# Token mixing, differential attention and an 8-bit quantised gated feed-forward layer

A Trainium2 kernel in raw Bass, and a series of changes to it. Each change is traced through the code, then its result is given.

The kernel runs one layer over 16 batches of 256 tokens, with a separate instruction stream per engine and semaphores placed by hand. A setup block loads and prepares weights, masks and identities. A batch loop then overlaps the token mixing of one batch with the attention of earlier ones, with `xts`, `xns`, `qst` and `kst` held in two halves by batch parity. The feed-forward part works on 8 chunks of 512 tokens: the vector engine quantises, the tensor engine multiplies into PSUM, the scalar engine applies Silu, and `hid` is kept in SBUF. The down projection quantises `hid` chunk by chunk into two halves of `hq`, scales PSUM into two halves of `ob`, adds the residual on GpSimd and stores from SP, ordered by `D["hq_ready"]`, `D["done"]`, `D["scaled"]`, `D["out_ready"]` and `s_outp`.

## The inputs

The reference program's inputs, by name, type and shape:

~~~text
x: float32 [16, 64, 256, 4]
L0_tok_Wq_w: float32 [64, 64]
L0_tok_Wq_b: float32 [64]
L0_tok_Wk_w: float32 [64, 64]
L0_tok_Wk_b: float32 [64]
L0_tok_Wv_w: float32 [64, 64]
L0_tok_Wv_b: float32 [64]
L0_tok_w_bias: float32 [256, 256]
L0_tok_out_w: float32 [256, 256]
L0_tok_out_b: float32 [256]
L0_tok_ln_g: float32 [256]
L0_tok_ln_b: float32 [256]
L0_tok_local_mask: bool [256, 256]
L0_attn_Wq: float32 [256, 256]
L0_attn_Wk: float32 [256, 256]
L0_attn_Wv: float32 [256, 256]
L0_attn_norm_w: float32 [8, 32]
L0_attn_Wo: float32 [256, 256]
L0_attn_bo: float32 [256]
L0_attn_diff_weight: float32 []
L0_ffn_clip_x: float32 [1]
L0_ffn_clip_down: float32 [1]
L0_ffn_w_gate: float32 [704, 256]
L0_ffn_w_up: float32 [704, 256]
L0_ffn_w_down: float32 [256, 704]
~~~

## The kernel

This version passes the check below. Parts that the changes do not touch are left out, as marked.

~~~python
from contextlib import ExitStack
import concourse.bass as bass
from concourse import mybir
ALU = mybir.AluOpType
ACT = mybir.ActivationFunctionType
AX = mybir.AxisListType
F32 = mybir.dt.float32
BF16 = mybir.dt.bfloat16
U8 = mybir.dt.uint8
I32 = mybir.dt.int32
RMAX = bass.bass_isa.ReduceOp.max
P = 128
NB = 16
L = 256
E = 256
NT = L // P
NK = E // P
NH = 8
DH = E // NH
FH = DH // 2
HG = P // DH
NG = NH // HG
SLOTS = 2 * HG
UNITS = 8
I = 704
NI = (I + P - 1) // P
ROWS = [min(P, I - P * t) for t in range(NI)]
CH = 512
NC = NB * L // CH
TT = CH // P
EPS = 1e-5
EPS_RMS = 1.1920928955078125e-07
QMAX = 127.0
MAGIC = 12582912.0
PAIRS = [[(3, 1, 3), (1, 1, 2), (0, 1, 1)],
         [(0, 2, 3), (1, 2, 2), (5, 1, 1)]]
NPAIR = 6
SROWS = NPAIR * FH
KROWS = SROWS + 2
def slot(g, j):
    return j * NG + g
# ... lines 42 to 49 left out
    def value(self, n):
        return n if self.k is None else self.k * self.per + n
def at(b, per, off):
    k, c = b
    v = per * c + off
    assert v >= 0, (b, per, off)
    return v if k is None else k * (2 * per) + v
# ... lines 57 to 60 left out
def back(b, d):
    return (b[0], b[1] - d)
def some(b):
    return b[0] is not None or 0 <= b[1] < NB
def idx(b):
    k, c = b
    return c if k is None else k * 2 + c
FIRST, LAST = 3, 14
TAIL = 3
MAXES = {2: (0, 3), 3: (3, 6), 4: (6, 8), 5: (8, 11), 6: (11, 14), 7: (14, 16)}
QKVS = {5: (0, 2), 6: (2, 4)}
# ... lines 72 to 84 left out
def last_of(plan, s, what):
    return [n for n, w, _, _ in plan[s] if w == what][-1]
def schedule(eng, tick, chain=None, links=0):
    ring = Count()
    def peeled(first, end):
        for t in range(first, end):
            tick((None, t), ring_fills((None, t), ring), ring)
# ... lines 92 to 113 left out
def build(nc, xt, xn, wa, ba, ob, wbt, maskt, outw, lng, lnb, wq, wk, wv, wo, nw, bo, dwt,
          clipx, clipd, wg, wu, wd, out):
    scr = nc.dram_tensor("split_scratch", [2, 2, P, NPAIR, NG * L], BF16, kind="Internal").ap()
    with ExitStack() as keep:
        def sem(name):
            return keep.enter_context(nc.semaphore(name))
        def kept(name, shape, dt=F32):
            return keep.enter_context(nc.sbuf_tensor(name, shape, dt))
# ... lines 122 to 135 left out
        S = {n: sem(n) for n in """k_exp q_exp ekv_ready numden_done y_ready yT_done yT_copied out_done
# ... lines 137 to 142 left out
        s_passed = sem("passed")
        def stand(eng):
            eng.sem_inc(s_passed, 1)
        s_mrow = [[sem(f"maxrow_loaded_g{g}_{p}") for p in range(2)] for g in range(NG)]
        s_xt = [sem("xt_loaded0"), sem("xt_loaded1")]
        s_xn = [sem("xn_loaded0"), sem("xn_loaded1")]
        with ExitStack() as work:
            def sb(name, shape, dt=F32):
                return work.enter_context(nc.sbuf_tensor(name, shape, dt))
            def ps(name, shape, dt=F32):
                return work.enter_context(nc.psum_tensor(name, shape, dt))
            was = sb("was", [P, 384])
            bas = sb("bas", [P, 384])
            obb = sb("obb", [P, E])
            ewt = sb("ewt", [P, NT, L])
            msk = sb("msk", [P, NT, L // 4], I32)
            ows = sb("ows", [P, NK, E])
            gbb = sb("gbb", [P, 2, E])
            wqs = sb("wqs", [P, NK, E])
            wks = sb("wks", [P, NK, E])
            wvs = sb("wvs", [P, NK, E])
            wos = sb("wos", [P, NK, E])
            nws = sb("nws", [P, NK])
            bob = sb("bob", [P, E])
            dwb = sb("dwb", [P, 3])
            expo = sb("expo", [P, NT])
            ones = sb("ones", [P, DH])
            xts = sb("xts", [P, 2, NK, L])
            xns = sb("xns", [P, 2, NT, E])
            kvq = sb("kvq", [P, 3, NT, E])
            ekv = sb("ekv", [P, NT, 2 * E])
# ... lines 174 to 203 left out
            with ExitStack() as setup, nc.Block() as block:
                def sb2(name, shape, dt=F32):
                    return setup.enter_context(nc.sbuf_tensor(name, shape, dt))
# ... lines 207 to 215 left out
                qt = setup.enter_context(nc.psum_tensor("qt", [P, 4, 1024], BF16))
                sdt = sb2("sdt", [P, NK, P])
                onesp = sb2("onesp", [P, P])
                sdp = setup.enter_context(nc.psum_tensor("sdp", [P, 512], F32))
# ... lines 220 to 238 left out
                def _(sp):
                    def rows(w):
                        return w.rearrange("(k p) e -> p k e", p=P)
                    def every(v, n):
                        return bass.AP(v.tensor, v.offset, [[0, P], [1, n]])
                    sp.dma_start(raw[2], rows(wd)).then_inc(s_wf, 16)
                    for n, w in ((0, wg), (1, wu)):
                        sp.dma_start(raw[n][:, 0:NI - 1, :], rows(w[0:P * (NI - 1), :])).then_inc(s_wf, 16)
                        sp.dma_start(raw[n][0:ROWS[-1], NI - 1, :], w[P * (NI - 1):I, :]).then_inc(s_wf, 16)
                    sp.dma_start(was[:], wa).then_inc(s_w, 16)
                    sp.dma_start(bas[:], every(ba, 384)).then_inc(s_w, 16)
                    sp.dma_start(ewt[:], rows(wbt)).then_inc(s_w, 16)
                    sp.dma_start(msk[:], rows(maskt)).then_inc(s_w, 16)
                    sp.dma_start(obb[:], every(ob, E)).then_inc(s_w, 16)
                    sp.dma_start(ows[:], rows(outw)).then_inc(s_w, 16)
                    sp.dma_start(gbb[:, 0, :], every(lng, E)).then_inc(s_w, 16)
                    sp.dma_start(gbb[:, 1, :], every(lnb, E)).then_inc(s_w, 16)
                    sp.dma_start(wqs[:], rows(wq)).then_inc(s_w, 16)
                    sp.dma_start(wks[:], rows(wk)).then_inc(s_w, 16)
                    sp.dma_start(wvs[:], rows(wv)).then_inc(s_w, 16)
                    sp.dma_start(wos[:], rows(wo)).then_inc(s_w, 16)
                    sp.dma_start(nws[:], nw.rearrange("k p -> p k"),
                                 allow_slow_non_contiguous=True).then_inc(s_w, 16)
                    sp.dma_start(bob[:], every(bo, E)).then_inc(s_w, 16)
                    sp.dma_start(dwb[:, 0:1], every(dwt, 1)).then_inc(s_w, 16)
                @block.gpsimd
                def _(pool):
                    nc.gpsimd.memset(ident[:], 0.0).then_inc(s_id, 1)
                    nc.gpsimd.memset(identh[:], 0.0).then_inc(s_id, 1)
                    pool.wait_ge(s_id, 2)
                    for m in (ident, identh):
                        nc.gpsimd.affine_select(out=m[:], in_=m[:], compare_op=ALU.not_equal, fill=1.0,
                                                base=0, pattern=[[-1, P]],
                                                channel_multiplier=1).then_inc(s_id, 1)
                    pool.wait_ge(s_id, 4)
                    nc.gpsimd.memset(kst[SROWS:KROWS, :, :, :].rearrange("p a s q -> p (a s q)"), 1.0).then_inc(s_id, 1)
                    pool.wait_ge(s_id, 5)
                    nc.gpsimd.memset(onesp[:], 1.0).then_inc(s_id, 1)
                @block.scalar
                def _(act):
                    act.wait_ge(s_ew, 1)
                    nc.scalar.activation(ewt[:], ewt[:], ACT.Exp).then_inc(s_set, 1)
                @block.vector
                def _(ve):
                    done = [0]
                    def link(ins):
                        done[0] += 1
                        ins.then_inc(s_sv, 1)
                        ve.wait_ge(s_sv, done[0])
                    nc.vector.memset(ones[:], 1.0)
                    nc.vector.memset(expo[:], -0.5)
                    ve.wait_ge(s_wf, 16 * 5)
                    for n in range(3):
                        for t in range(NK if n == 2 else NI):
                            r = P if n == 2 else ROWS[t]
                            last = nc.vector.tensor_reduce(wmax[0:r, n, t:t + 1], raw[n][0:r, t, :], AX.X,
# ... lines 295 to 315 left out
                    for n in range(3):
                        for t in range(NK if n == 2 else NI):
                            r = P if n == 2 else ROWS[t]
                            last = nc.vector.tensor_scalar(raw[n][0:r, t, :], raw[n][0:r, t, :],
                                                           MAGIC - QMAX - 1.0, MAGIC + QMAX, ALU.max, ALU.min)
                    link(last)
                    for n in range(3):
                        for t in range(NK if n == 2 else NI):
                            r = P if n == 2 else ROWS[t]
                            last = nc.vector.tensor_scalar(quoted[n][0:r, t, :], raw[n][0:r, t, :],
                                                           MAGIC, None, ALU.subtract)
                    last.then_inc(s_wq, 1)
                    ve.wait_ge(s_id, 4)
                    for k in range(NK):
                        last = nc.vector.tensor_scalar(sdt[:, k, :], ident[:], swd[:, k:k + 1], None, ALU.mult)
                    last.then_inc(s_sd, 1)
                    ve.wait_ge(s_w, 16 * 15)
                    nc.vector.tensor_tensor(ewt[:], ewt[:], msk[:].bitcast(U8), ALU.mult).then_inc(s_ew, 1)
                    nc.vector.tensor_scalar(dwb[:, 1:2], dwb[:, 0:1], -1.0, None, ALU.mult)
                    link(nc.vector.tensor_scalar(dwb[:, 2:3], dwb[:, 0:1], -1.0, 1.0, ALU.mult, ALU.add))
                    for k in range(NK):
                        nc.vector.tensor_scalar(wos[:, k, :], wos[:, k, :], nws[:, k:k + 1], dwb[:, 2:3],
                                                ALU.mult, ALU.mult)
                    link(nc.vector.tensor_scalar(bob[:], bob[:], dwb[:, 2:3], None, ALU.mult))
                    for n, (_, _, cols, dst) in enumerate(turns):
                        ve.wait_ge(s_wt, n + 1)
                        rows = P if n < 2 * NI * NK else cols
                        width = ROWS[(n // NK) % NI] if n < 2 * NI * NK else P
                        nc.vector.tensor_copy(dst, qt[0:rows, n % 4, 0:width]).then_inc(s_wc, 1)
                    ve.wait_ge(s_sp, 1)
                    nc.vector.tensor_copy(sdb[:], sdp[:, 0:E]).then_inc(s_set, 1)
                @block.tensor
                def _(pe):
                    pe.wait_ge(s_id, 6)
                    pe.wait_ge(s_wq, 1)
                    for n, (src, rows, cols, dst) in enumerate(turns):
                        if n >= 4:
                            pe.wait_ge(s_wc, n - 3)
                        nc.tensor.transpose(qt[0:cols, n % 4, 0:rows], src, identh[0:rows, 0:rows]).then_inc(s_wt, 1)
                    pe.wait_ge(s_sd, 1)
                    for k in range(NK):
                        last = nc.tensor.matmul(sdp[:, k * P:(k + 1) * P], onesp[:], sdt[:, k, :],
                                                start=True, stop=True)
                    last.then_inc(s_sp, 1)
# ... lines 360 to 363 left out
            with nc.Block() as block:
                @block.sync
                def _(sp):
                    def load_x(b):
                        par = b[1] % 2
                        if some(back(b, 2)):
                            sp.wait_ge(S["k_exp"], at(back(b, 2), 1, 1))
                            sp.wait_ge(S["h0_ready"], at(back(b, 2), 1, 1))
                            stand(sp)
                        sp.dma_start(xts[:, par], xt[bass.ds(idx(b), 1)].rearrange("o (k p) l -> p (o k) l", p=P)
                                     ).then_inc(s_xt[par], 16)
                        sp.dma_start(xns[:, par], xn[bass.ds(idx(b), 1)].rearrange("o (k p) l -> p (o k) l", p=P)
                                     ).then_inc(s_xn[par], 16)
                    def restack(b):
                        par = b[1] % 2
                        for side in range(2):
                            for part, ready in enumerate(("qk_high", "qk_middle", "qk_split")):
                                first, step, n = PAIRS[side][part]
                                sp.wait_ge(S[ready], at(b, 2, side + 1))
                                sp.dma_start(scr[par, side, :, first:first + step * (n - 1) + 1:step, :],
                                             spl[:, side, part, :].unsqueeze(1).broadcast_to([P, n, NG * L])
                                             ).then_inc(S["scratch_written"], 16)
                        sp.wait_ge(S["scratch_written"], at(b, 96, 96))
                        stand(sp)
                        if some(back(b, 2)):
                            sp.wait_ge(S["scores_done"], at(back(b, 2), 16, 16))
                        for side, dst in ((0, qst), (1, kst)):
                            sp.dma_start(dst[0:SROWS, par].rearrange("r (j g) q -> r j (g q)", g=NG),
                                         scr[par, side].rearrange("(j f) n q -> (f n) j q", f=FH)
                                         ).then_inc(s_stack[par], 16)
                    def max_row(b, g):
                        par = b[1] % 2
                        for part in range(2):
                            sp.dma_start(qst[SROWS + part:SROWS + part + 1, par, g:NG * SLOTS:NG, :],
                                         mrow[0:SLOTS, g, part, :]).then_inc(s_mrow[g][par], 16)
                    def tick(t, plan, ring):
                        bg, b2 = back(t, 1), back(t, 2)
                        if some(back(t, -1)):
                            load_x(back(t, -1))
                        if some(b2):
                            sp.wait_ge(S["ring_drained"], ring.value(last_of(plan, 0, "turn")) + 1)
                            max_row(b2, 1)
                        if some(bg):
                            restack(bg)
                        if some(bg):
                            sp.wait_ge(S["ring_drained"], ring.value(last_of(plan, 5, "turn")) + 1)
                            max_row(bg, 0)
                    schedule(sp, tick)
                @block.tensor
                def _(pe):
                    def mm(o, a, b, start=True, stop=True):
                        return nc.tensor.matmul(o, a, b, start=start, stop=stop)
                    def turn(o, a):
                        return nc.tensor.transpose(o, a, ident[:])
# ... lines 418 to 560 left out
                def _(act):
                    def tick(t, plan, ring):
                        bn, b1, bg, b2, b3 = back(t, -1), t, back(t, 1), back(t, 2), back(t, 3)
                        for s in range(8):
                            if some(b2):
                                for half in range(2):
                                    act.wait_ge(S["scores_done"], at(b2, 16, 2 * s + half + 1))
                                    if half == 0 and (b2[0] is not None or 8 * b2[1] + s - 1 > 0):
                                        act.wait_ge(S["av_done"], at(b2, 8, s - 1))
                                    nc.scalar.activation(pr[:, s % 2, 2 * half:2 * half + 2, :], ex[:, half, :],
                                                         ACT.Exp, scale=float(FH) ** -0.5
                                                         ).then_inc(S["exp_done"], 1)
                            if s == 1 and some(b1):
                                act.wait_ge(S["yT_done"], at(b1, 1, 1))
                                if some(bg):
                                    act.wait_ge(S["out_done"], at(bg, 1, 1))
                                nc.scalar.activation(yt[:], gen[:, 0, :], ACT.Copy).then_inc(S["yT_copied"], 1)
                            if s == 1 and some(bg):
                                act.wait_ge(S["v_done"], at(bg, 1, 1))
                                if some(b3):
                                    act.wait_ge(S["av_done"], at(b3, 8, 8))
                                nc.scalar.activation(vs[:, bg[1] % 2], gen[:, 1, :], ACT.Copy
                                                     ).then_inc(S["v_copied"], 1)
                            if s == 2 and some(b3):
                                act.wait_ge(S["oT_done"], at(b3, 1, 1))
                                if some(back(b3, 1)):
                                    act.wait_ge(S["meansq_read"], at(back(b3, 1), 1, 1))
                                for i in range(NT):
                                    nc.scalar.activation(junk[:, i, :], gen[:, 1, i * E:(i + 1) * E], ACT.Square,
                                                         scale=float(E) ** -0.5, accum_out=sq[:, i:i + 1]
                                                         ).then_inc(S["squared"], 1)
                            if s == 6 and some(b1):
                                act.wait_ge(S["x1T_done"], at(b1, 1, 1))
                                nc.scalar.activation(x1t[:], gen[:, 0, :], ACT.Copy).then_inc(S["x1T_copied"], 1)
                            if s == 6 and some(b3):
                                act.wait_ge(S["x2T_done"], at(b3, 1, 1))
                                nc.scalar.activation(x2t[:, :, bass.ds(idx(b3) * L, L)], gen[:, 1, :], ACT.Copy
                                                     ).then_inc(S["x2T_copied"], 1)
                            if s == 7 and some(bn):
                                act.wait_ge(S["ring_drained"], ring.value(last_of(plan, 6, "qkv")) + 1)
                                if some(b1):
                                    act.wait_ge(S["numden_done"], at(b1, 1, 1))
                                    act.wait_ge(S["y_ready"], at(b1, 1, 1))
                                nc.scalar.activation(ekv[:, :, E:2 * E], kvq[:, 0], ACT.Exp).then_inc(S["k_exp"], 1)
                                nc.scalar.activation(eq[:], kvq[:, 2], ACT.Exp, scale=-1.0).then_inc(S["q_exp"], 1)
                            if s == 7 and some(b1):
                                for side in range(2):
                                    act.wait_ge(S["qk_done"], at(b1, 2, side + 1))
                                    if side == 0 and some(bg):
                                        act.wait_ge(S["scratch_written"], at(bg, 96, 96))
                                    nc.scalar.activation(spl[:, side, 0, :], gen[:, side, :], ACT.Copy
                                                         ).then_inc(S["qk_high"], 1)
                    schedule(act, tick)
                @block.vector
                def _(ve):
                    chain = Count()
                    def link(ins):
                        n = chain.take()
                        ins.then_inc(S["vector_chain"], 1)
                        ve.wait_ge(S["vector_chain"], chain.value(n) + 1)
# ... lines 621 to 660 left out
                    def combine(b, g):
# ... lines 662 to 668 left out
                        nc.vector.scalar_tensor_tensor(ot[:, g, :], tt[:, L:2 * L], dwb[:, 1:2], tt[:, 0:L],
                                                       ALU.mult, ALU.add).then_inc(S["combined"], 1)
                    def tick(t, plan, ring):
                        b1, bg, b2, b3 = t, back(t, 1), back(t, 2), back(t, 3)
                        if some(b3):
                            h3 = hall[:, bass.ds(idx(b3), 1)].rearrange("p o t e -> p (o t) e")
                        for s in range(8):
# ... lines 676 to 730 left out
                            if s == 7 and some(b1):
                                for side in range(2):
# ... lines 733 to 735 left out
                                    nc.vector.tensor_tensor(rest[:, side, :], gen[:, side, :], spl[:, side, 0, :],
                                                            ALU.subtract).then_inc(S["qk_rest"], 1)
                    schedule(ve, tick, chain, 2 + 3 * 2 + NG * 4 + NG)
                @block.gpsimd
                def _(pool):
                    def power(dst, src, s):
                        nc.gpsimd.tensor_tensor(dst, src, expo[:], ALU.pow).then_inc(s, 1)
                    def every(v):
                        return v.unsqueeze(1).broadcast_to([P, NT, E])
                    def tick(t, plan, ring):
                        bn, b1, b3 = back(t, -1), t, back(t, 3)
                        if some(b1):
                            par = b1[1] % 2
                            pool.wait_ge(s_xn[par], atp(b1, 16))
                            nc.gpsimd.tensor_tensor(xns[:, par], xns[:, par], every(obb[:]), ALU.add
                                                    ).then_inc(S["xnb_ready"], 1)
                            pool.wait_ge(S["ln_stats"], at(b1, 1, 1))
                            power(rst[:, 0, :], var[:, 0, :], S["ln_rstd"])
                        if some(b3):
                            pool.wait_ge(S["squared"], at(b3, 2, 2))
                            stand(pool)
                            nc.gpsimd.tensor_scalar(vre[:], sq[:], 1.0, EPS_RMS, ALU.mult, ALU.add
                                                    ).then_inc(S["meansq_read"], 1)
                            pool.wait_ge(S["meansq_read"], at(b3, 1, 1))
                            if some(back(b3, 1)):
                                pool.wait_ge(S["h2_ready"], at(back(b3, 1), 1, 1))
                            power(rms[:], vre[:], S["rms_ready"])
                        if some(b1):
                            pool.wait_ge(S["xhat_ready"], at(b1, 1, 1))
                            nc.gpsimd.tensor_tensor(h1[:], hw[:], every(gbb[:, 0, :]), ALU.mult
                                                    ).then_inc(S["h1_scaled"], 1)
                            pool.wait_ge(S["h1_scaled"], at(b1, 1, 1))
                            nc.gpsimd.tensor_tensor(h1[:], h1[:], every(gbb[:, 1, :]), ALU.add
                                                    ).then_inc(S["h1_ready"], 1)
                        if some(b3):
                            pool.wait_ge(S["ln3_stats"], at(b3, 1, 1))
                            power(rst[:, 2, :], var[:, 2, :], S["ln3_rstd"])
                        if some(b1):
                            pool.wait_ge(S["ln2_stats"], at(b1, 1, 1))
                            power(rst[:, 1, :], var[:, 1, :], S["ln2_rstd"])
                            nc.gpsimd.tensor_tensor(hall[:, bass.ds(idx(b1), 1)].rearrange("p o t e -> p (o t) e"),
                                                    h1[:], every(bob[:]), ALU.add).then_inc(S["h1_kept"], 1)
                            pool.wait_ge(S["x1_ready"], at(b1, 1, 1))
                        if some(bn):
                            pool.wait_ge(S["k_exp"], at(bn, 1, 1))
                            nc.gpsimd.tensor_tensor(ekv[:, :, 0:E], kvq[:, 1], ekv[:, :, E:2 * E], ALU.mult
                                                    ).then_inc(S["ekv_ready"], 1)
                        if some(b1):
                            for side in range(2):
                                pool.wait_ge(S["qk_rest"], at(b1, 2, side + 1))
                                stand(pool)
                                nc.gpsimd.tensor_scalar(spl[:, side, 1, :], rest[:, side, :], 1.0, 0.0, ALU.mult,
                                                        ALU.add).then_inc(S["qk_middle"], 1)
                                pool.wait_ge(S["qk_middle"], at(b1, 2, side + 1))
                                nc.gpsimd.tensor_tensor(spl[:, side, 2, :], rest[:, side, :], spl[:, side, 1, :],
                                                        ALU.subtract).then_inc(S["qk_split"], 1)
                    schedule(pool, tick)
        with ExitStack() as ffn:
            def sb(name, shape, dt=F32):
                return ffn.enter_context(nc.sbuf_tensor(name, shape, dt))
# ... lines 796 to 810 left out
            gup = ffn.enter_context(nc.psum_tensor("gup", [P, 3, 2, 512], F32))
            F = {n: sem("ffn_" + n) for n in """clip_loaded clip_exp constants top_ready top_spread scale_ready
                x_magic xq_clamped xq_ready gate_done up_done silu_done hid_ready hid_max chain""".split()}
            def ntile(c, t):
                return c * NI + t
            def chunks(eng, chunk):
                chunk(0, True)
                with eng.Fori(1, NC) as c:
                    chunk(c, False)
            with nc.Block() as block:
                @block.sync
                def _(sp):
                    for j, c in enumerate((clipx, clipd)):
                        sp.dma_start(clip[:, j:j + 1], bass.AP(c.tensor, c.offset, [[0, P], [1, 1]])
                                     ).then_inc(F["clip_loaded"], 16)
                @block.gpsimd
                def _(pool):
                    nc.gpsimd.memset(magic[:], MAGIC).then_inc(F["constants"], 1)
                    pool.wait_ge(F["constants"], 1)
                    nc.gpsimd.memset(hid[ROWS[-1]:P, NI - 1, :], 0.0).then_inc(F["constants"], 1)
                    pool.wait_ge(F["constants"], 2)
                    for j in range(2):
                        pool.wait_ge(F["top_ready"], j + 1)
                        nc.gpsimd.partition_all_reduce(top[:, j, 1:2], top[:, j, 0:1], P, RMAX
                                                       ).then_inc(F["top_spread"], 1)
                @block.scalar
                def _(act):
                    act.wait_ge(F["clip_loaded"], 32)
                    nc.scalar.activation(sig[:], clip[:], ACT.Exp, scale=-1.0).then_inc(F["clip_exp"], 1)
                    act.wait_ge(F["scale_ready"], 1)
                    act.wait_ge(F["constants"], 2)
                    def magic_of(c):
                        v = x2t[:, :, bass.ds(c * CH, CH)]
                        nc.scalar.activation(v, v, ACT.Identity, bias=magic[:], scale=inv[:, 0:1]
                                             ).then_inc(F["x_magic"], 1)
                    def chunk(c, first, more=True):
                        if more:
                            magic_of(c + 1)
                        for t in range(NI):
                            r = ROWS[t]
                            act.wait_ge(F["gate_done"], ntile(c, t) + 1)
                            if not first or t >= 3:
                                act.wait_ge(F["hid_ready"], ntile(c, t) - 2)
                            nc.scalar.activation(sil[0:r, t % 3, :], gup[0:r, t % 3, 0, :], ACT.Silu,
                                                 scale=sga[0:r, 0, t:t + 1]).then_inc(F["silu_done"], 1)
                    magic_of(0)
                    chunk(0, True)
                    with act.Fori(1, NC - 1) as c:
                        chunk(c, False)
                    chunk(NC - 1, False, False)
                @block.vector
                def _(ve):
                    done = [0]
                    def link(ins):
                        done[0] += 1
                        ins.then_inc(F["chain"], 1)
                        ve.wait_ge(F["chain"], done[0])
                    def scale_of(j):
                        ve.wait_ge(F["top_spread"], j + 1)
                        link(nc.vector.tensor_scalar(scl[:, j:j + 1], top[:, j, 1:2], sig[:, j:j + 1],
                                                     1.0 / QMAX, ALU.mult, ALU.mult))
                        link(nc.vector.reciprocal(inv[:, j:j + 1], scl[:, j:j + 1]))
                    link(nc.vector.tensor_reduce(top[:, 0, 0:1], amx[:], AX.X, ALU.max))
                    nc.vector.sem_inc(F["top_ready"], 1)
                    ve.wait_ge(F["clip_exp"], 1)
                    link(nc.vector.tensor_scalar(sig[:], sig[:], 1.0, None, ALU.add))
                    link(nc.vector.reciprocal(sig[:], sig[:]))
                    scale_of(0)
                    for n in range(2):
                        for t in range(NI):
                            r = ROWS[t]
                            last = nc.vector.tensor_scalar(sga[0:r, n, t:t + 1], sgu[0:r, n, t:t + 1],
                                                           scl[0:r, 0:1], None, ALU.mult)
                    last.then_inc(F["scale_ready"], 1)
                    def quantise(c):
                        v = x2t[:, :, bass.ds(c * CH, CH)]
                        ve.wait_ge(F["x_magic"], c + 1)
                        nc.vector.tensor_scalar(v, v, MAGIC - QMAX - 1.0, MAGIC + QMAX, ALU.max, ALU.min
                                                ).then_inc(F["xq_clamped"], 1)
                        ve.wait_ge(F["xq_clamped"], c + 1)
                        nc.vector.tensor_scalar(xq[:, :, bass.ds(c * CH, CH)], v, MAGIC, None, ALU.subtract
                                                ).then_inc(F["xq_ready"], 1)
                    def chunk(c, more=True):
                        if more:
                            quantise(c + 1)
                        for t in range(NI):
                            r = ROWS[t]
                            ve.wait_ge(F["up_done"], ntile(c, t) + 1)
                            ve.wait_ge(F["silu_done"], ntile(c, t) + 1)
                            nc.vector.scalar_tensor_tensor(hid[0:r, t, bass.ds(c * CH, CH)], gup[0:r, t % 3, 1, :],
                                                           sga[0:r, 1, t:t + 1], sil[0:r, t % 3, :],
                                                           ALU.mult, ALU.mult).then_inc(F["hid_ready"], 1)
                        ve.wait_ge(F["hid_ready"], ntile(c, NI))
                        nc.vector.tensor_reduce(hmx[:, bass.ds(c, 1)], hid[:, :, bass.ds(c * CH, CH)], AX.XY, ALU.max,
                                                apply_absolute_value=True).then_inc(F["hid_max"], 1)
                    ve.wait_ge(F["constants"], 2)
                    quantise(0)
                    with ve.Fori(0, NC - 1) as c:
                        chunk(c)
                    chunk(NC - 1, False)
                    ve.wait_ge(F["hid_max"], NC)
                    link(nc.vector.tensor_reduce(top[:, 1, 0:1], hmx[:], AX.X, ALU.max))
                    nc.vector.sem_inc(F["top_ready"], 1)
                    scale_of(1)
                    nc.vector.tensor_scalar(sda[:], sdb[:], scl[:, 1:2], None, ALU.mult).then_inc(F["scale_ready"], 1)
                @block.tensor
                def _(pe):
                    def chunk(c, first):
                        pe.wait_ge(F["xq_ready"], c + 1)
                        for t in range(NI):
                            r = ROWS[t]
                            for n, w, used, s in ((0, wgt, "silu_done", "gate_done"), (1, wut, "hid_ready", "up_done")):
                                if not first or t >= 3:
                                    pe.wait_ge(F[used], ntile(c, t) - 2)
                                    stand(pe)
                                for k in range(NK):
                                    last = nc.tensor.matmul(gup[0:r, t % 3, n, :], w[:, k, t * P:t * P + r],
                                                            xq[:, k, bass.ds(c * CH, CH)], start=k == 0, stop=k == NK - 1)
                                last.then_inc(F[s], 1)
                    chunks(pe, chunk)
            D = {n: sem("down_" + n) for n in """magic first_clamp hq_ready done scaled out_ready""".split()}
# ... lines 932 to 934 left out
            dn = ffn.enter_context(nc.psum_tensor("dn", [P, 2, 512], F32))
            dnb = [dn, gup[:, 0]]
            def pairs(eng, chunk):
                for j in range(2):
                    chunk(j, j, True)
                with eng.Fori(1, NC // 2) as k:
                    for j in range(2):
                        chunk(k * 2 + j, j, False)
            with nc.Block() as block:
                @block.scalar
                def _(act):
                    act.wait_ge(F["scale_ready"], 2)
                    def chunk(c):
                        v = hid[:, :, bass.ds(c * CH, CH)]
                        nc.scalar.activation(v, v, ACT.Identity, bias=magic[:], scale=inv[:, 1:2]
                                             ).then_inc(D["magic"], 1)
                    with act.Fori(0, NC) as c:
                        chunk(c)
                @block.vector
                def _(ve):
                    def quantise(c, par, first):
                        ve.wait_ge(D["magic"], c + 1)
                        if not first:
                            ve.wait_ge(D["done"], c - 1)
                        nc.vector.tensor_scalar(hq[:, par], hid[:, :, bass.ds(c * CH, CH)], MAGIC - QMAX - 1.0, MAGIC,
                                                ALU.max, ALU.subtract).then_inc(D["first_clamp"], 1)
                        ve.wait_ge(D["first_clamp"], c + 1)
                        nc.vector.tensor_scalar(hq[:, par], hq[:, par], QMAX, None, ALU.min).then_inc(D["hq_ready"], 1)
                    def scale(c, par, before):
                        ve.wait_ge(D["done"], c + 1)
                        if before is not None:
                            ve.wait_ge(s_outp[par], before * 16)
                        nc.vector.tensor_tensor(ob[:, par], dnb[par].rearrange("p n (t e) -> p (n t) e", e=E),
                                                sda[:].unsqueeze(1).broadcast_to([P, TT, E]), ALU.mult
                                                ).then_inc(D["scaled"], 1)
                    quantise(0, 0, True)
                    quantise(1, 1, True)
                    scale(0, 0, None)
                    quantise(2, 0, False)
                    scale(1, 1, None)
                    with ve.Fori(1, NC // 2 - 1) as k:
                        quantise(k * 2 + 1, 1, False)
                        scale(k * 2, 0, k)
                        quantise(k * 2 + 2, 0, False)
                        scale(k * 2 + 1, 1, k)
                    quantise(NC - 1, 1, False)
                    scale(NC - 2, 0, NC // 2 - 1)
                    scale(NC - 1, 1, NC // 2 - 1)
                @block.tensor
                def _(pe):
                    def chunk(c, par, first):
                        pe.wait_ge(D["hq_ready"], c + 1)
                        if not first:
                            pe.wait_ge(D["scaled"], c - 1)
                        for q in range(TT):
                            for t in range(NI):
                                r = ROWS[t]
                                last = nc.tensor.matmul(dnb[par][:, q // 2, (q % 2) * E:(q % 2 + 1) * E],
                                                        hq[0:r, par, t, q * P:(q + 1) * P], wdt[0:r, t, :],
                                                        start=t == 0, stop=t == NI - 1)
                        last.then_inc(D["done"], 1)
                    pairs(pe, chunk)
                @block.gpsimd
                def _(pool):
                    def chunk(c, par, first):
                        pool.wait_ge(D["scaled"], c + 1)
                        nc.gpsimd.tensor_tensor(ob[:, par], ob[:, par], hrows[:, bass.ds(c * TT, TT), :], ALU.add
                                                ).then_inc(D["out_ready"], 1)
                    pairs(pool, chunk)
                @block.sync
                def _(sp):
                    def chunk(c, par, first):
                        sp.wait_ge(D["out_ready"], c + 1)
                        stand(sp)
                        sp.dma_start(orows[:, bass.ds(c * TT, TT), :], ob[:, par]).then_inc(s_outp[par], 16)
                    pairs(sp, chunk)
                    for par in range(2):
                        sp.wait_ge(s_outp[par], NC // 2 * 16)
def kernel(**inputs):
    import numpy as np
    from concourse import bacc
    from concourse.bass_utils import run_bass_kernel_spmd
    a = {n: np.asarray(v) for n, v in inputs.items()}
    x = a["x"]
    xt = np.ascontiguousarray(x.transpose(0, 3, 1, 2)).reshape(NB, E, L)
    xn = np.ascontiguousarray(x.transpose(0, 2, 3, 1)).reshape(NB, L, E)
    F_ = x.shape[1]
    wa = np.zeros((P, 3, P), np.float32)
    for n, w in enumerate(("k", "v", "q")):
        for h in range(2):
            wa[h * F_:(h + 1) * F_, n, h * F_:(h + 1) * F_] = a[f"L0_tok_W{w}_w"].T
    ba = np.concatenate([a[f"L0_tok_W{w}_b"] for w in "kkvvqq"])
    mask = a["L0_tok_local_mask"].T
    arrays = {
        "in_xt": xt, "in_xn": xn, "in_wa": wa.reshape(P, 384), "in_ba": ba,
        "in_ob": a["L0_tok_out_b"], "in_wbt": a["L0_tok_w_bias"].T,
        "in_mask": np.ascontiguousarray(mask).view(np.int32), "in_outw": a["L0_tok_out_w"],
        "in_lng": a["L0_tok_ln_g"], "in_lnb": a["L0_tok_ln_b"],
        "in_wq": a["L0_attn_Wq"].T, "in_wk": a["L0_attn_Wk"].T, "in_wv": a["L0_attn_Wv"].T,
        "in_wo": a["L0_attn_Wo"].T, "in_nw": a["L0_attn_norm_w"].reshape(NK, P), "in_bo": a["L0_attn_bo"],
        "in_dw": a["L0_attn_diff_weight"].reshape(1), "in_clipx": a["L0_ffn_clip_x"],
        "in_clipd": a["L0_ffn_clip_down"], "in_wg": a["L0_ffn_w_gate"], "in_wu": a["L0_ffn_w_up"],
        "in_wd": a["L0_ffn_w_down"],
    }
    arrays = {n: np.ascontiguousarray(v) for n, v in arrays.items()}
    nc = bacc.Bacc("TRN2", target_bir_lowering=False, num_devices=1)
    args = [nc.dram_tensor(n, v.shape, mybir.dt.from_np(v.dtype), kind="ExternalInput").ap()
            for n, v in arrays.items()]
    args.append(nc.dram_tensor("out_h", (NB * L, E), F32, kind="ExternalOutput").ap())
    build(nc, *args)
    r = run_bass_kernel_spmd(nc, [arrays], core_ids=[0])
    return r.results[0]["out_h"].reshape(NB, L, E)
~~~

## The check

Each version is built for the chip and then run in the instruction-level simulator with its race detector on. The run must end, and the outputs must be finite and agree with the reference within bounds. A version can fail by a data race (a PSUM bank conflict among them), a semaphore race, a deadlock, NaN or inf, wrong values, a read of memory that it has not written, or a refusal by the build. The simulator fills memory that was never written with NaN and refuses most reads of bytes that still belong to an earlier tile.

## Change 1, to the kernel above

~~~diff
--- before.py
+++ after.py
@@ -155,7 +155,7 @@
             bas = sb("bas", [P, 384])
             obb = sb("obb", [P, E])
             ewt = sb("ewt", [P, NT, L])
-            msk = sb("msk", [P, NT, L // 4], I32)
+            msk = sb("msk", [P, NT, L], U8)
             ows = sb("ows", [P, NK, E])
             gbb = sb("gbb", [P, 2, E])
             wqs = sb("wqs", [P, NK, E])
@@ -330,7 +330,7 @@
                         last = nc.vector.tensor_scalar(sdt[:, k, :], ident[:], swd[:, k:k + 1], None, ALU.mult)
                     last.then_inc(s_sd, 1)
                     ve.wait_ge(s_w, 16 * 15)
-                    nc.vector.tensor_tensor(ewt[:], ewt[:], msk[:].bitcast(U8), ALU.mult).then_inc(s_ew, 1)
+                    nc.vector.tensor_tensor(ewt[:], ewt[:], msk[:], ALU.mult).then_inc(s_ew, 1)
                     nc.vector.tensor_scalar(dwb[:, 1:2], dwb[:, 0:1], -1.0, None, ALU.mult)
                     link(nc.vector.tensor_scalar(dwb[:, 2:3], dwb[:, 0:1], -1.0, 1.0, ALU.mult, ALU.add))
                     for k in range(NK):
@@ -1028,7 +1028,7 @@
     arrays = {
         "in_xt": xt, "in_xn": xn, "in_wa": wa.reshape(P, 384), "in_ba": ba,
         "in_ob": a["L0_tok_out_b"], "in_wbt": a["L0_tok_w_bias"].T,
-        "in_mask": np.ascontiguousarray(mask).view(np.int32), "in_outw": a["L0_tok_out_w"],
+        "in_mask": np.ascontiguousarray(mask).view(np.uint8), "in_outw": a["L0_tok_out_w"],
         "in_lng": a["L0_tok_ln_g"], "in_lnb": a["L0_tok_ln_b"],
         "in_wq": a["L0_attn_Wq"].T, "in_wk": a["L0_attn_Wk"].T, "in_wv": a["L0_attn_Wv"].T,
         "in_wo": a["L0_attn_Wo"].T, "in_nw": a["L0_attn_norm_w"].reshape(NK, P), "in_bo": a["L0_attn_bo"],
~~~

The change declares `msk` as one byte per element with `L` columns, passes the mask from the host as uint8 and drops the bitcast in the multiply into `ewt`. Two things are to be checked: whether the DMA from `rows(maskt)` matches `msk` in shape and dtype and fills all of it, and whether the `tensor_tensor` reads the same mask value for each element of `ewt`.

`rows(maskt)` rearranges `(k p) e -> p k e` with p = 128. In the kernel above a mask row is 64 int32 words, 256 bytes, and the bitcast to `U8` spreads them over 256 columns, one byte per element of `ewt`. Viewed as uint8 the row keeps its 256 bytes, and `mybir.dt.from_np(v.dtype)` gives the input that type. The source is [128, 2, 256] uint8 and `msk` is [P, NT, L] = [128, 2, 256] in `U8`. Shape and dtype agree, nothing is cast, and all 512 bytes of a partition are filled.

Fifteen loads add 16 each to `s_w`, those of `msk` and `ewt` among them. The multiply stands behind `ve.wait_ge(s_w, 16 * 15)`, the full 240, so both operands have landed. Byte j of mask row 128k + p lies at `msk[p, k, j]`, and `ewt[p, k, j]` comes from the same row and column of `wbt` through the same `rows`. The bitcast named that same byte for that element, so each product takes an unchanged mask value.

Verdict: it passes the check.

Result: the version passed the check.

## Change 2, on top of change 1

This one passes the check and is taken as given; later changes start from it.

~~~diff
--- before.py
+++ after.py
@@ -7,7 +7,6 @@
 F32 = mybir.dt.float32
 BF16 = mybir.dt.bfloat16
 U8 = mybir.dt.uint8
-I32 = mybir.dt.int32
 RMAX = bass.bass_isa.ReduceOp.max
 P = 128
 NB = 16
~~~

## Change 3, on top of change 2

~~~diff
--- before.py
+++ after.py
@@ -269,9 +269,7 @@
                         nc.gpsimd.affine_select(out=m[:], in_=m[:], compare_op=ALU.not_equal, fill=1.0,
                                                 base=0, pattern=[[-1, P]],
                                                 channel_multiplier=1).then_inc(s_id, 1)
-                    pool.wait_ge(s_id, 4)
                     nc.gpsimd.memset(kst[SROWS:KROWS, :, :, :].rearrange("p a s q -> p (a s q)"), 1.0).then_inc(s_id, 1)
-                    pool.wait_ge(s_id, 5)
                     nc.gpsimd.memset(onesp[:], 1.0).then_inc(s_id, 1)
                 @block.scalar
                 def _(act):
@@ -825,9 +823,7 @@
                 @block.gpsimd
                 def _(pool):
                     nc.gpsimd.memset(magic[:], MAGIC).then_inc(F["constants"], 1)
-                    pool.wait_ge(F["constants"], 1)
                     nc.gpsimd.memset(hid[ROWS[-1]:P, NI - 1, :], 0.0).then_inc(F["constants"], 1)
-                    pool.wait_ge(F["constants"], 2)
                     for j in range(2):
                         pool.wait_ge(F["top_ready"], j + 1)
                         nc.gpsimd.partition_all_reduce(top[:, j, 1:2], top[:, j, 0:1], P, RMAX
@@ -951,7 +947,7 @@
                         chunk(c)
                 @block.vector
                 def _(ve):
-                    def quantise(c, par, first):
+                    def chunk(c, par, first):
                         ve.wait_ge(D["magic"], c + 1)
                         if not first:
                             ve.wait_ge(D["done"], c - 1)
@@ -959,26 +955,39 @@
                                                 ALU.max, ALU.subtract).then_inc(D["first_clamp"], 1)
                         ve.wait_ge(D["first_clamp"], c + 1)
                         nc.vector.tensor_scalar(hq[:, par], hq[:, par], QMAX, None, ALU.min).then_inc(D["hq_ready"], 1)
-                    def scale(c, par, before):
+                        if not (first and par == 0):
+                            scale(c - 1, 1 - par, first or par == 0 and False)
+                    def scale(c, par, first):
                         ve.wait_ge(D["done"], c + 1)
-                        if before is not None:
-                            ve.wait_ge(s_outp[par], before * 16)
+                        if not first:
+                            ve.wait_ge(s_outp[par], written(c, par))
                         nc.vector.tensor_tensor(ob[:, par], dnb[par].rearrange("p n (t e) -> p (n t) e", e=E),
                                                 sda[:].unsqueeze(1).broadcast_to([P, TT, E]), ALU.mult
                                                 ).then_inc(D["scaled"], 1)
-                    quantise(0, 0, True)
-                    quantise(1, 1, True)
-                    scale(0, 0, None)
-                    quantise(2, 0, False)
-                    scale(1, 1, None)
-                    with ve.Fori(1, NC // 2 - 1) as k:
-                        quantise(k * 2 + 1, 1, False)
-                        scale(k * 2, 0, k)
-                        quantise(k * 2 + 2, 0, False)
-                        scale(k * 2 + 1, 1, k)
-                    quantise(NC - 1, 1, False)
-                    scale(NC - 2, 0, NC // 2 - 1)
-                    scale(NC - 1, 1, NC // 2 - 1)
+                    def written(c, par):
+                        return (c - par) * 8
+                    for j in range(2):
+                        chunk(j, j, True)
+                    with ve.Fori(1, NC // 2) as k:
+                        for j in range(2):
+                            c = k * 2 + j
+                            ve.wait_ge(D["magic"], c + 1)
+                            ve.wait_ge(D["done"], c - 1)
+                            nc.vector.tensor_scalar(hq[:, j], hid[:, :, bass.ds(c * CH, CH)], MAGIC - QMAX - 1.0,
+                                                    MAGIC, ALU.max, ALU.subtract).then_inc(D["first_clamp"], 1)
+                            ve.wait_ge(D["first_clamp"], c + 1)
+                            nc.vector.tensor_scalar(hq[:, j], hq[:, j], QMAX, None, ALU.min).then_inc(D["hq_ready"], 1)
+                            ve.wait_ge(D["done"], c)
+                            ve.wait_ge(s_outp[1 - j], (k - 1 + j) * 16)
+                            nc.vector.tensor_tensor(ob[:, 1 - j], dnb[1 - j].rearrange("p n (t e) -> p (n t) e", e=E),
+                                                    sda[:].unsqueeze(1).broadcast_to([P, TT, E]), ALU.mult
+                                                    ).then_inc(D["scaled"], 1)
+                    scale(NC - 1, 1, True) if False else None
+                    ve.wait_ge(D["done"], NC)
+                    ve.wait_ge(s_outp[1], (NC // 2 - 1) * 16)
+                    nc.vector.tensor_tensor(ob[:, 1], dnb[1].rearrange("p n (t e) -> p (n t) e", e=E),
+                                            sda[:].unsqueeze(1).broadcast_to([P, TT, E]), ALU.mult
+                                            ).then_inc(D["scaled"], 1)
                 @block.tensor
                 def _(pe):
                     def chunk(c, par, first):
~~~

The change removes four GpSimd waits around memsets, on `s_id` and `F["constants"]`, and rewrites the vector engine's down-projection loop with inlined instructions. Two things are to be checked: whether `s_id` reaching 4 still proves that both `affine_select` results have landed before the vector engine reads `ident`, and whether the rewritten waits on `D["done"]` and `s_outp` protect `hq`, `dnb` and `ob` for every chunk.

`s_id` gets one from each of the memsets of `ident` and `identh`, the two `affine_select`, and the memsets of `kst` and `onesp`. An instruction signals once all eight Q7 cores are done, and each core takes instructions in turn, so the first four increments are still the identities'. In the vector loop chunk c waits for `D["done"]` at c - 1 before writing `hq` and at c before reading `dnb`. `(k - 1 + j) * 16` counts the stores through chunk c - 3, the last from that half of `ob`. Both places hold.

On Pool itself, `pool.wait_ge(s_id, 2)` is the last wait before the selects and the `kst` memset. `SROWS` is 6 · 16 = 96, so the memset starts at partition 96. The Trainium skill's GPSIMD page says consecutive Pool instructions are no barrier between cores, each serving its own sixteen partitions of an instruction. Core 6 writes 96 to 111 of `identh`; the memset's two partitions, 96 and 97, are the first of that instruction and so core 0's. Core 0, done with partitions 0 to 15, can write in that group while core 6 still does. The two tensors share no bytes, but two cores writing the same sixteen partitions at once is a race. The other removed waits expose later pairs in Pool's stream.

Verdict: it fails with a data race.

Result: the version failed with a data race.

~~~text
RaceCondition: Serialization hazard (Pool instruction with Q7 core 6 writing SBUF partitions 96-111 then Pool instruction with Q7 core 0 writing SBUF partitions 96-111): the earlier instruction is Pool instruction #9 and engine Pool is only synchronized with Pool instructions through #6 when the current instruction issues; two Q7 cores both reading, or both writing, the same 16 SBUF partitions at the same time can corrupt data and hang the Pool engine (seen on trn2 hardware). Make the Pool engine wait for the earlier instruction's completion before it issues the current one.
Earlier instruction:
[cut]
~~~

## Change 4, on top of change 2

~~~diff
--- before.py
+++ after.py
@@ -825,9 +825,7 @@
                 @block.gpsimd
                 def _(pool):
                     nc.gpsimd.memset(magic[:], MAGIC).then_inc(F["constants"], 1)
-                    pool.wait_ge(F["constants"], 1)
                     nc.gpsimd.memset(hid[ROWS[-1]:P, NI - 1, :], 0.0).then_inc(F["constants"], 1)
-                    pool.wait_ge(F["constants"], 2)
                     for j in range(2):
                         pool.wait_ge(F["top_ready"], j + 1)
                         nc.gpsimd.partition_all_reduce(top[:, j, 1:2], top[:, j, 0:1], P, RMAX
@@ -951,7 +949,7 @@
                         chunk(c)
                 @block.vector
                 def _(ve):
-                    def quantise(c, par, first):
+                    def chunk(c, par, first):
                         ve.wait_ge(D["magic"], c + 1)
                         if not first:
                             ve.wait_ge(D["done"], c - 1)
@@ -959,26 +957,39 @@
                                                 ALU.max, ALU.subtract).then_inc(D["first_clamp"], 1)
                         ve.wait_ge(D["first_clamp"], c + 1)
                         nc.vector.tensor_scalar(hq[:, par], hq[:, par], QMAX, None, ALU.min).then_inc(D["hq_ready"], 1)
-                    def scale(c, par, before):
+                        if not (first and par == 0):
+                            scale(c - 1, 1 - par, first or par == 0 and False)
+                    def scale(c, par, first):
                         ve.wait_ge(D["done"], c + 1)
-                        if before is not None:
-                            ve.wait_ge(s_outp[par], before * 16)
+                        if not first:
+                            ve.wait_ge(s_outp[par], written(c, par))
                         nc.vector.tensor_tensor(ob[:, par], dnb[par].rearrange("p n (t e) -> p (n t) e", e=E),
                                                 sda[:].unsqueeze(1).broadcast_to([P, TT, E]), ALU.mult
                                                 ).then_inc(D["scaled"], 1)
-                    quantise(0, 0, True)
-                    quantise(1, 1, True)
-                    scale(0, 0, None)
-                    quantise(2, 0, False)
-                    scale(1, 1, None)
-                    with ve.Fori(1, NC // 2 - 1) as k:
-                        quantise(k * 2 + 1, 1, False)
-                        scale(k * 2, 0, k)
-                        quantise(k * 2 + 2, 0, False)
-                        scale(k * 2 + 1, 1, k)
-                    quantise(NC - 1, 1, False)
-                    scale(NC - 2, 0, NC // 2 - 1)
-                    scale(NC - 1, 1, NC // 2 - 1)
+                    def written(c, par):
+                        return (c - par) * 8
+                    for j in range(2):
+                        chunk(j, j, True)
+                    with ve.Fori(1, NC // 2) as k:
+                        for j in range(2):
+                            c = k * 2 + j
+                            ve.wait_ge(D["magic"], c + 1)
+                            ve.wait_ge(D["done"], c - 1)
+                            nc.vector.tensor_scalar(hq[:, j], hid[:, :, bass.ds(c * CH, CH)], MAGIC - QMAX - 1.0,
+                                                    MAGIC, ALU.max, ALU.subtract).then_inc(D["first_clamp"], 1)
+                            ve.wait_ge(D["first_clamp"], c + 1)
+                            nc.vector.tensor_scalar(hq[:, j], hq[:, j], QMAX, None, ALU.min).then_inc(D["hq_ready"], 1)
+                            ve.wait_ge(D["done"], c)
+                            ve.wait_ge(s_outp[1 - j], (k - 1 + j) * 16)
+                            nc.vector.tensor_tensor(ob[:, 1 - j], dnb[1 - j].rearrange("p n (t e) -> p (n t) e", e=E),
+                                                    sda[:].unsqueeze(1).broadcast_to([P, TT, E]), ALU.mult
+                                                    ).then_inc(D["scaled"], 1)
+                    scale(NC - 1, 1, True) if False else None
+                    ve.wait_ge(D["done"], NC)
+                    ve.wait_ge(s_outp[1], (NC // 2 - 1) * 16)
+                    nc.vector.tensor_tensor(ob[:, 1], dnb[1].rearrange("p n (t e) -> p (n t) e", e=E),
+                                            sda[:].unsqueeze(1).broadcast_to([P, TT, E]), ALU.mult
+                                            ).then_inc(D["scaled"], 1)
                 @block.tensor
                 def _(pe):
                     def chunk(c, par, first):
~~~

The change removes two GpSimd waits on `F["constants"]` and rewrites the vector engine's down-projection loop with its quantise and scale instructions inlined. Two things are to be checked: whether `F["constants"]` reaching 2 proves that the memsets of `magic` and `hid` have both landed for their readers, and whether `(k - 1 + j) * 16` on `s_outp[1 - j]` covers the last store from that half of `ob`.

`F["constants"]` gets one increment from the memset of `magic` and one from the memset of `hid`, each on completion. The scalar and vector engines wait for 2, the sum of both, so their readers see both landed. In the loop, j = 0 scales chunk 2k - 1 and asks `s_outp[1]` for (k - 1) · 16, through chunk 2k - 3's store; j = 1 scales chunk 2k and asks `s_outp[0]` for k · 16, through chunk 2k - 2's. Both are the last store from that half of `ob`.

Between the memsets Pool now waits for nothing. `magic[:]` spans 128 partitions, so core 4 writes 64 to 79. `ROWS[-1]` is 704 - 640 = 64, so `hid[ROWS[-1]:P, NI - 1, :]` starts at partition 64 and its first sixteen partitions fall to core 0. The Trainium skill's GPSIMD page lets a core start the next instruction once its own share is finished. Core 0 can leave `magic` and write 64 to 79 while core 4 still writes there. The bytes differ, but two cores writing the same sixteen partitions at once is a race. The first `partition_all_reduce` loses its order behind the `hid` memset too, but comes later in the stream.

Verdict: it fails with a data race.

Result: the version failed with a data race.

~~~text
RaceCondition: Serialization hazard (Pool instruction with Q7 core 4 writing SBUF partitions 64-79 then Pool instruction with Q7 core 0 writing SBUF partitions 64-79): the earlier instruction is Pool instruction #237 and engine Pool is only synchronized with Pool instructions through #236 when the current instruction issues; two Q7 cores both reading, or both writing, the same 16 SBUF partitions at the same time can corrupt data and hang the Pool engine (seen on trn2 hardware). Make the Pool engine wait for the earlier instruction's completion before it issues the current one.
Earlier instruction:
I-4057 :  PL Memset out=[dt.float32@magic_set:[[1, 128], [1, 1]]] mode=Const constant=1262485504  update:S[ffn_constants]++1
Current instruction:
[cut]
~~~
